# A change to a kernel

A Trainium2 kernel in raw Bass. Each change is traced through the code before it is run; then its result is given, and at the end why.

## The inputs

From the reference program:

~~~python
kernel_name = 'mk_adaln_d1_jaxref_r8_9bf67d'
~~~

The reference program's inputs, by name, type and shape:

~~~text
L0_attn_x: float32 [4, 256, 256]
L0_attn_Wq: float32 [256, 256]
L0_attn_bq: float32 [256]
L0_attn_Wk: float32 [256, 256]
L0_attn_bk: float32 [256]
L0_attn_Wv: float32 [256, 256]
L0_attn_bv: float32 [256]
L0_attn_Wo: float32 [256, 256]
L0_attn_bo: float32 [256]
L0_ffn_gate_kernel: float32 [256, 8]
L0_ffn_w0_kernel: float32 [8, 256, 512]
L0_ffn_w1_kernel: float32 [8, 256, 512]
L0_ffn_wo_kernel: float32 [8, 512, 256]
L0_c: float32 [4, 256]
L0_wmod: float32 [256, 1536]
~~~

## The kernel

This version passes the check below. Parts that the changes do not touch are left out, as marked.

~~~python
from contextlib import ExitStack
import concourse.bass as bass
from concourse import mybir
F32 = mybir.dt.float32
F32R = mybir.dt.float32r
BF16 = mybir.dt.bfloat16
I32 = mybir.dt.int32
U32 = mybir.dt.uint32
ALU = mybir.AluOpType
ACT = mybir.ActivationFunctionType
AX = mybir.AxisListType
P = 128
B, L, D = 4, 256, 256
HEADS, DH = 16, 16
NE, F = 8, 512
KC = D // P
QT = L // P
T = B * QT
NG = HEADS // 2
HR = 64
K_MAX = 3 * DH
K_SUB = K_MAX + 2
FC = F // P
NT = (2 * B * L + NE * (P - 1)) // P
TOK, E1, W2, DW = range(4)
EPS = 1e-5
def adaln_block(nc, x, wq, bq, wk, bk, wv, bv, wo, bo, gate, w0, w1, wout, cT, wmod, out):
    ctx = ExitStack()
    with ctx:
        top = [16512]
        def at(name, shape, dt, offset):
            return nc.alloc_sbuf_tensor_at(name, shape, dt, offset=offset)
        def sb(name, shape, dt):
            n = 4 if dt != BF16 else 2
            for s in shape[1:]:
                n *= s
            t = at(name, shape, dt, top[0])
            top[0] += (n + 31) // 32 * 32
            return t
        def sem(name):
            return ctx.enter_context(nc.semaphore(name))
# ... lines 42 to 81 left out
        on = at("on", [P, QT, D], F32, late + 20480)
        ohi = at("ohi", [P, KC, L], F32R, late + 22528)
        olo = at("olo", [P, KC, L], F32R, late + 24576)
        rden = sb("rden", [P, HEADS], F32)
        h2r = sb("h2r", [P, QT, D], F32)
        info = sb("info", [P, QT, 4], F32)
        pad_info = sb("pad_info", [P, 4], F32)
        h2T = sb("h2T", [P, KC, L], F32)
        iota8 = sb("iota8", [P, NE], F32)
        region = sb("region", [P, NE], F32)
        steps = sb("steps", [P, NE], F32)
        ones8 = sb("ones8", [P, NE], F32)
        tile_no = sb("tile_no", [P, NT], F32)
        tile_row = sb("tile_row", [P, NT], F32)
        token = sb("token", [P, T], F32)
        pad_row = sb("pad_row", [P, 1], F32)
        upper = sb("upper", [P, P], BF16)
        ones_bf = sb("ones_bf", [P, P], BF16)
        lg = sb("lg", [P, QT, NE], F32)
# ... lines 101 to 107 left out
        picked = sb("picked", [P, T, NE], BF16)
        pos = sb("pos", [P, QT, NE], F32)
        slotf = sb("slotf", [P, QT, 2], F32)
        slot = sb("slot", [P, QT, 2], U32)
        count = sb("count", [P, NE], F32)
        tiles = sb("tiles", [P, NE], F32)
        tend = sb("tend", [P, NE], F32)
# ... lines 115 to 117 left out
        pick = sb("pick", [P, NT, NE], F32)
        prod = sb("prod", [P, NT, NE], F32)
        texp = sb("texp", [P, NT], F32)
        tbase = sb("tbase", [P, NT], F32)
        tcount = sb("tcount", [P, NT], F32)
        trow = sb("trow", [P, NT], F32)
        valid = sb("valid", [P, NT], F32)
        gidx = sb("gidx", [P, NT], U32)
        texp_i = sb("texp_i", [P, NT], I32)
        gcur = [sb(f"gcur{i}", [P, 1], U32) for i in range(2)]
        ecur = [sb(f"ecur{i}", [P, 1], F32) for i in range(2)]
        tok = [sb(f"tok{i}", [P, 1], U32) for i in range(2)]
        wgt = [sb(f"wgt{i}", [P, 1], F32) for i in range(2)]
        wtmp = [sb(f"wtmp{i}", [P, 1], F32) for i in range(2)]
        tokg = [sb(f"tokg{i}", [P, 1], U32) for i in range(2)]
        inf = [sb(f"inf{i}", [P, 4], F32) for i in range(2)]
        xg = [sb(f"xg{i}", [P, D], F32) for i in range(2)]
        xT = [sb(f"xT{i}", [P, KC, P], F32) for i in range(2)]
        act0 = [sb(f"act0{i}", [P, F], F32) for i in range(2)]
        inter = [sb(f"inter{i}", [P, F], F32) for i in range(2)]
        iT = [sb(f"iT{i}", [P, FC, P], F32) for i in range(2)]
        ys = [sb(f"ys{i}", [P, D], F32) for i in range(2)]
        acc = sb("acc", [P, T, D], F32)
        assert top[0] <= nc.sbuf_usable_end, top[0]
        ps_s = [ctx.enter_context(nc.psum_tensor(f"ps_s{i}", [P, 2, L], F32)) for i in range(2)]
        ps_t = [ctx.enter_context(nc.psum_tensor(f"ps_t{i}", [P, 2, QT * L], F32)) for i in range(2)]
        ps_pv = ctx.enter_context(nc.psum_tensor("ps_pv", [P, 2, L], F32))
        ps_w = ctx.enter_context(nc.psum_tensor("ps_w", [P, 512], F32))
# ... lines 146 to 149 left out
        ps_x = ps_w[:, 0:KC * P].rearrange("p (k t) -> p k t", k=KC)
        ps_i = ps_pv[:].rearrange("p a b -> p (a b)")
        ps_y = [ps_s[i][:, 0, :] for i in range(2)]
        info_d = nc.dram_tensor("routed", (NE * B * L + P, 4), F32, kind="Internal").ap()
        h2_d = nc.dram_tensor("h2_rows", (B * L + P, D), F32, kind="Internal").ap()
        acc_d = nc.dram_tensor("mixture_sums", (B * L + P, D), F32, kind="Internal").ap()
        scratch = nc.dram_tensor("qk_scratch", (B, 4, D, L), F32, kind="Internal").ap()
        mod_d = nc.dram_tensor("mod_scratch", (4, B, D), F32, kind="Internal").ap()
# ... lines 158 to 206 left out
        wo_ps = sem("wo_ps")
# ... lines 208 to 212 left out
        pad_out = sem("pad_out")
# ... lines 214 to 224 left out
        slot_ok = sem("slot_ok")
        routed = sem("routed")
        count_ps = sem("count_ps")
        plan_ok = sem("plan_ok")
# ... lines 229 to 232 left out
        act0_ok = sem("act0_ok")
        inter_ok = sem("inter_ok")
        i_ps = sem("i_ps")
        cur_ok = sem("cur_ok")
        tokg_ok = sem("tokg_ok")
        inf_in = [sem(f"inf_in{i}") for i in range(2)]
        h2_out = sem("h2_out")
        zeros_out = sem("zeros_out")
        pool_waited = sem("pool_waited")
        tok_ok = sem("tok_ok")
        wtmp_ok = sem("wtmp_ok")
        pos_ok = sem("pos_ok")
        iT_ok = sem("iT_ok")
        y_ps = sem("y_ps")
        wgt_ok = sem("wgt_ok")
        ys_ok = sem("ys_ok")
# ... lines 249 to 252 left out
        def landed(b):
            return 64 * (b // 2 + 1)
        block = ctx.enter_context(nc.Block())
        @block.sync
        def _(sp):
            def rows(w):
                return w.rearrange("(k p) n -> p k n", p=P)
# ... lines 260 to 274 left out
            sp.dma_start(acc_d.rearrange("(t p) d -> p t d", p=P),
                         h2T[:, 0, :].unsqueeze(1).broadcast_to([P, T + 1, D])).then_inc(pad_out, 16)
            sp.dma_start(h2_d[B * L:B * L + P], h2T[:, 0, :]).then_inc(pad_out, 16)
            n = (NE * B * L + P) * 4 // P
            sp.dma_start(info_d.rearrange("(p r) c -> p (r c)", p=P),
                         h2T[:].rearrange("p k t -> p (k t)")[:, 0:n]).then_inc(zeros_out, 16)
            sp.wait_ge(zeros_out, 16)
            sp.dma_start(info_d[NE * B * L:NE * B * L + P], pad_info[:]).then_inc(pad_out, 16)
            sp.wait_ge(mrow_ok, 3)
            for i, (r, c) in ((GA, (32, 0)), (SBI, (32, D)), (CB1, (64, 0)), (GB, (64, D))):
                sp.dma_start(mod_d[i], mrow[r:r + B, c:c + D]).then_inc(mod_out, 16)
# ... lines 286 to 306 left out
            def maxima(b):
                p = b % 2
                sp.wait_ge(mhi_ok, b + 1)
                sp.wait_ge(mlo_ok, b + 1)
                for hp in range(2):
                    for i in range(2):
                        r = HR * hp + K_MAX + i
                        sp.dma_start(qs[r:r + 1, p, :, :].bitcast(F32),
                                     mneg[NG * hp:NG * hp + NG, i, :].bitcast(F32)).then_inc(m_in[p], 16)
            def experts(first, n):
                for e in range(first, first + n):
                    for i, w in enumerate((w0, w1)):
                        sp.dma_start(w01[:, e, :, F * i:F * i + F], rows(w[e])).then_inc(w01_in, 16)
# ... lines 320 to 329 left out
            for e in range(NE):
                sp.dma_start(wex[:, e], wout[e].rearrange("(m p) d -> p m d", p=P)).then_inc(wex_in, 16)
            sp.wait_ge(y_added[0], 16 * ((NT + 1) // 2))
            sp.wait_ge(y_added[1], 16 * (NT // 2))
            for b in range(B):
                sp.dma_start(acc[:, QT * b:QT * b + QT, :],
                             acc_d[L * b:L * b + L].rearrange("(t p) d -> p t d", p=P)).then_inc(acc_in[b], 16)
            for b in range(B):
                sp.wait_ge(res_ok, b + 1)
# ... lines 339 to 342 left out
        def _(pool):
            chain = [0]
            def link(ins):
                chain[0] += 1
                ins.then_inc(pool_chain, 1)
                pool.wait_ge(pool_chain, chain[0])
            link(nc.gpsimd.memset(ident[:], 0.0))
            nc.gpsimd.affine_select(out=ident[:], in_=ident[:], compare_op=ALU.not_equal, fill=1.0, base=0,
                                    pattern=[[-1, P]], channel_multiplier=1).then_inc(ident_ok, 1)
            link(nc.gpsimd.memset(mhalf[:], -0.5))
            nc.gpsimd.memset(va[:], 1.0).then_inc(ones_ok, 1)
            for p in range(2):
                nc.gpsimd.memset(ks[:, p].bitcast(F32), 1.0).then_inc(ones_ok, 1)
            for t, pattern, base, mult in ((iota8[:], [[1, NE]], 0, 0), (region[:], [[B * L, NE]], 0, 0),
                                           (steps[:], [[P, NE]], 0, 0), (tile_no[:], [[1, NT]], 0, 0),
                                           (tile_row[:], [[P, NT]], 0, 1), (token[:], [[P, T]], 0, 1),
                                           (pad_row[:], [[0, 1]], NE * B * L, 1)):
                nc.gpsimd.iota(t, pattern, base=base, channel_multiplier=mult, allow_small_or_imprecise_dtypes=True)
            link(nc.gpsimd.memset(upper[:], 1.0))
            nc.gpsimd.affine_select(out=upper[:], in_=upper[:], compare_op=ALU.is_gt, fill=0.0, base=0,
                                    pattern=[[1, P]], channel_multiplier=-1)
            nc.gpsimd.memset(ones8[:], 1.0)
            nc.gpsimd.memset(ones_bf[:], 1.0).then_inc(const_ok, 1)
            link(nc.gpsimd.memset(pad_info[:], 0.0))
            nc.gpsimd.iota(pad_info[:, TOK:TOK + 1], [[0, 1]], base=B * L, channel_multiplier=1,
                           allow_small_or_imprecise_dtypes=True).then_inc(pad_ok, 1)
            nc.gpsimd.memset(h2T[:], 0.0).then_inc(pad_ok, 1)
            def rsqrt(ln, b):
                pool.wait_ge(var_ok, B * ln + b + 1)
                s = slice(QT * b, QT * b + QT)
                nc.gpsimd.tensor_tensor(rstd[:, ln, s], veps[:, ln, s], mhalf[:], ALU.pow).then_inc(rstd_ok, 1)
            for b in range(B):
                rsqrt(0, b)
            pool.wait_ge(gates_in, 64)
            pool.wait_ge(small_in, 80)
            for b in range(B):
                link(nc.gpsimd.tensor_tensor(gbo[:], bo_b[:], gates[:, GA, b, :], ALU.mult))
                pool.wait_ge(h1n_ok, b + 1)
                for t in range(QT):
                    last = nc.gpsimd.tensor_tensor(xs[:, QT * b + t, :], xs[:, QT * b + t, :], gbo[:], ALU.add)
                    link(last)
                pool.sem_inc(xb_ok, 1)
            def modulate(b):
                rsqrt(1, b)
                pool.wait_ge(h2n_ok, b + 1)
                h = h2r[:]
                for i, op in ((CB1, ALU.mult), (SBI, ALU.add)):
                    g = gates[:, i, b, :].unsqueeze(1).broadcast_to([P, QT, D])
                    last = nc.gpsimd.tensor_tensor(h, h, g, op)
                    if op == ALU.mult:
                        link(last)
                last.then_inc(h2_ok, 1)
                pool.wait_ge(h2_ok, b + 1)
                pool.dma_start(h2_d[L * b:L * b + L].rearrange("(t p) d -> p t d", p=P), h).then_inc(h2_out, 16)
            def route(b):
                pool.wait_ge(slot_ok, b + 1)
                if b == 0:
                    pool.wait_ge(pad_out, 48)
                for t in range(QT):
                    for c in range(2):
                        nc.gpsimd.indirect_dma_start(
                            out=info_d, out_offset=bass.IndirectOffsetOnAxis(ap=slot[:, t, c:c + 1], axis=0),
                            in_=info[:, t, :], in_offset=None).then_inc(routed, 16)
            for b in range(B):
                modulate(b)
                route(b)
            def apart():
                pool.sem_inc(pool_waited, 1)
            def fetch(j, par):
                nc.gpsimd.tensor_copy(gcur[par][:], gidx[:, bass.ds(j, 1)]).then_inc(cur_ok, 1)
                nc.gpsimd.tensor_copy(ecur[par][:], texp[:, bass.ds(j, 1)]).then_inc(cur_ok, 1)
                pool.wait_ge(cur_ok, 2 * j + 2)
                apart()
                nc.gpsimd.indirect_dma_start(
                    out=inf[par][:], out_offset=None, in_=info_d,
                    in_offset=bass.IndirectOffsetOnAxis(ap=gcur[par][:], axis=0)).then_inc(inf_in[par], 16)
            def gather(i, par, wait=True):
                j = 2 * i + par
                pool.wait_ge(inf_in[par], 16 * i + 16)
                apart()
                nc.gpsimd.tensor_copy(tokg[par][:], inf[par][:, TOK:TOK + 1]).then_inc(tokg_ok, 1)
                pool.wait_ge(tokg_ok, j + 1)
                if wait:
                    pool.wait_ge(x_ps, j - 1)
                apart()
                nc.gpsimd.indirect_dma_start(
                    out=xg[par][:], out_offset=None, in_=h2_d,
                    in_offset=bass.IndirectOffsetOnAxis(ap=tokg[par][:], axis=0)).then_inc(xg_in[par], 16)
            def weigh(i, par):
                j = 2 * i + par
                g = inf[par]
                nc.gpsimd.tensor_copy(tok[par][:], g[:, TOK:TOK + 1]).then_inc(tok_ok, 1)
                nc.gpsimd.tensor_scalar(wtmp[par][:], g[:, E1:E1 + 1], ecur[par][:], g[:, DW:DW + 1],
                                        ALU.is_equal, ALU.mult).then_inc(wtmp_ok, 1)
                pool.wait_ge(wtmp_ok, j + 1)
                apart()
                nc.gpsimd.tensor_tensor(wgt[par][:], wtmp[par][:], g[:, W2:W2 + 1], ALU.add).then_inc(wgt_ok, 1)
            def add_rows(i, par):
                j = 2 * i + par
                pool.wait_ge(ys_ok, j + 3)
                pool.wait_ge(tok_ok, j + 1)
                if not isinstance(i, int) or i + par:
                    pool.wait_ge(y_added[1 - par], 16 * i + 16 * par)
                apart()
                nc.gpsimd.indirect_dma_start(
                    out=acc_d, out_offset=bass.IndirectOffsetOnAxis(ap=tok[par][:], axis=0),
                    in_=ys[par][:], in_offset=None, compute_op=ALU.add).then_inc(y_added[par], 16)
            pool.wait_ge(routed, 64 * B)
            pool.wait_ge(h2_out, 16 * B)
            pool.wait_ge(plan_ok, 1)
            fetch(0, 0)
            fetch(1, 1)
            gather(0, 0, wait=False)
            gather(0, 1, wait=False)
            weigh(0, 0)
            fetch(2, 0)
            n = (NT - 3) // 2
            def two_tiles(i):
                for par in range(2):
                    gather(i + 1, par)
                    add_rows(i, par)
                    weigh(i + par, 1 - par)
                    fetch(2 * i + par + 3, 1 - par)
            two_tiles(0)
            with pool.Fori(1, n) as i:
                two_tiles(i)
            gather(n + 1, 0)
            add_rows(n, 0)
            weigh(n, 1)
            add_rows(n, 1)
            weigh(n + 1, 0)
            add_rows(n + 1, 0)
        @block.scalar
        def _(act):
            act.wait_ge(c_in, 16)
            nc.scalar.activation(sc[:], cT_sb[:], ACT.Silu).then_inc(silu_ok, 1)
            def project(b):
                act.wait_ge(hT_ps, b + 1)
                act.wait_ge(modT_ok, 1)
                if b:
                    act.wait_ge(h_ok, b)
                for k in range(KC):
                    nc.scalar.activation(hT[:, k, :], ps_wk[:, k, :], ACT.Identity, scale=modT[:, 2 + k, b:b + 1],
                                         bias=modT[:, k, b:b + 1]).then_inc(hT_ok, 1)
                act.wait_ge(small_in, 80)
                for i, (done, ready) in enumerate(((q_ps, qhi_ok), (k_ps, khi_ok))):
                    act.wait_ge(done, b + 1)
                    if b:
                        act.wait_ge(qk_out[(b - 1) % 2], landed(b - 1))
                    for m in range(KC):
                        last = nc.scalar.activation(qk[:, 2 * i, m, :], ps_qk[i][:, m, :], ACT.Identity,
                                                    bias=bqk[:, i, m:m + 1])
                    last.then_inc(ready, 1)
            def maxima(b):
                act.wait_ge(mT_ps, b + 1)
                if b:
                    act.wait_ge(m_in[(b - 1) % 2], landed(b - 1))
                nc.scalar.activation(mneg[:, 0, :], ps_w[0:HEADS, 0:L], ACT.Copy, scale=-1.0).then_inc(mhi_ok, 1)
            def exponentials(b, g):
                u = NG * b + g
                act.wait_ge(t_ps, u + 1)
                if u >= 4:
                    act.wait_ge(pv_ps, u // 2 - 1)
                nc.scalar.activation(probs[:, g % 4], ps_t[g % 2][:], ACT.Exp, scale=1.0 / DH).then_inc(exp_ok, 1)
            def keep_o(b, half):
                act.wait_ge(pv_ps, 4 * b + 2 * half + 2)
                if b:
                    act.wait_ge(tr1_ps, QT * b)
                nc.scalar.activation(oT[:, 2 * half:2 * half + 2, :], ps_pv[:], ACT.Copy).then_inc(oT_ok, 1)
            def split_o(b):
                act.wait_ge(tr2_ps, b + 1)
                if b:
                    act.wait_ge(wo_ps, b)
                nc.scalar.activation(ohi[:], ps_wk, ACT.Copy).then_inc(ohi_ok, 1)
            def keep_h2T(b):
                act.wait_ge(h2T_ps, b + 1)
                if b:
                    act.wait_ge(lg_ps, b)
                else:
                    act.wait_ge(pad_out, 48)
                nc.scalar.activation(h2T[:], ps_wk, ACT.Copy).then_inc(h2T_ok, 1)
            def exp_gap(b):
                act.wait_ge(dlt_ok, b + 1)
                nc.scalar.activation(edlt[:], dlt[:], ACT.Exp).then_inc(edlt_ok, 1)
# ... lines 527 to 550 left out
            def keep_x(i, par):
                j = 2 * i + par
                act.wait_ge(x_ps, j + 1)
                nc.scalar.activation(xT[par][:], ps_x, ACT.Copy).then_inc(xT_ok, 1)
            def silu(i, par):
                j = 2 * i + par
                act.wait_ge(hid_ps, j + 1)
                act.wait_ge(inter_ok, j + 1)
                nc.scalar.activation(act0[par][:], ps_h[par][:, 0, :], ACT.Silu).then_inc(act0_ok, 1)
            def scale_y(i, par):
                j = 2 * i + par
                act.wait_ge(y_ps, j + 1)
                act.wait_ge(wgt_ok, j + 1)
                if not isinstance(i, int) or i:
                    act.wait_ge(y_added[par], 16 * i)
                nc.scalar.activation(ys[par][:], ps_y[par], ACT.Copy, scale=wgt[par][:]).then_inc(ys_ok, 1)
            act.sem_inc(ys_ok, 2)
            keep_x(0, 0)
            keep_x(0, 1)
            silu(0, 0)
            n = (NT - 3) // 2
            def two_tiles(i):
                for par in range(2):
                    silu(i + par, 1 - par)
                    scale_y(i, par)
                    keep_x(i + 1, par)
# ... lines 577 to 586 left out
        def _(dve):
            chain = [0]
            def link(ins):
                chain[0] += 1
                ins.then_inc(dve_chain, 1)
                dve.wait_ge(dve_chain, chain[0])
            def variance(ln, b):
                for t in range(QT):
                    link(nc.vector.bn_stats(stats[:, t, :], xs[:, QT * b + t, :]))
                    link(nc.vector.bn_aggr(mv[:, ln, QT * b + t, :], stats[:, t, :]))
                nc.vector.tensor_scalar(veps[:, ln, QT * b:QT * b + QT], mv[:, ln, QT * b:QT * b + QT, 1],
                                        EPS, None, ALU.add).then_inc(var_ok, 1)
            def normalise(b):
                dve.wait_ge(rstd_ok, b + 1)
                if b:
                    dve.wait_ge(hT_ps, b)
                for t in range(QT):
                    i = QT * b + t
                    last = nc.vector.tensor_scalar(h1n[:, t, :], xs[:, i, :], mv[:, 0, i, 0:1], rstd[:, 0, i:i + 1],
                                                   ALU.subtract, ALU.mult)
                last.then_inc(h1n_ok, 1)
# ... lines 608 to 630 left out
            def row_max(b, u):
                hp, qt, gg = u % 2, u // 8, u // 2 % 4
                dve.wait_ge(s_ps, 16 * b + u + 1)
                nc.vector.reduce_max(mx[:, b % 2, qt, NG * hp + 2 * gg:NG * hp + 2 * gg + 2], ps_s[hp][:],
                                     AX.X).then_inc(mx_ok, 1)
            def maxima(b):
                dve.wait_ge(mhi_ok, b + 1)
                nc.vector.scalar_tensor_tensor(out=mneg[:, 1, :], in0=ps_w[0:HEADS, 0:L], scalar=-1.0,
                                               in1=mneg[:, 0, :].bitcast(F32), op0=ALU.mult,
                                               op1=ALU.subtract).then_inc(mlo_ok, 1)
            def divide(b, qt):
                o = ps_w[:].rearrange("p (h c) -> p h c", h=HEADS)
                dve.wait_ge(tr1_ps, QT * b + qt + 1)
                link(nc.vector.reciprocal(rden[:], o[:, :, DH]))
                nc.vector.tensor_tensor(on[:, qt, :].rearrange("p (h d) -> p h d", h=HEADS), o[:, :, 0:DH],
                                        rden[:].unsqueeze(2).broadcast_to([P, HEADS, DH]),
                                        ALU.mult).then_inc(on_ok, 1)
            def split_o(b):
                dve.wait_ge(ohi_ok, b + 1)
                nc.vector.tensor_tensor(olo[:], ps_wk, ohi[:].bitcast(F32), ALU.subtract).then_inc(olo_ok, 1)
            def residual(b):
                dve.wait_ge(wo_ps, b + 1)
                dve.wait_ge(xb_ok, b + 1)
                ga = gates[:, GA, b, :].unsqueeze(1).broadcast_to([P, QT, D])
                link(nc.vector.tensor_tensor(on[:], ps_wk, ga, ALU.mult))
                s = xs[:, QT * b:QT * b + QT, :]
                nc.vector.tensor_tensor(s, on[:], s, ALU.add).then_inc(x2_ok, 1)
                dve.wait_ge(x2_ok, b + 1)
                variance(1, b)
            def normalise2(b):
                dve.wait_ge(rstd_ok, B + b + 1)
                if b:
                    dve.wait_ge(h2_out, 16 * b)
                    dve.wait_ge(h2T_ps, b)
                for t in range(QT):
                    i = QT * b + t
                    last = nc.vector.tensor_scalar(h2r[:, t, :], xs[:, i, :], mv[:, 1, i, 0:1], rstd[:, 1, i:i + 1],
                                                   ALU.subtract, ALU.mult)
                last.then_inc(h2n_ok, 1)
            def choose(b):
# ... lines 671 to 674 left out
                for t in range(QT):
                    link(nc.vector.max(m8[:, t, :], lg[:, t, :]))
                    link(nc.vector.max_index(i8[:, t, :], m8[:, t, :], lg[:, t, :]))
                nc.vector.tensor_tensor(dlt[:], m8[:, :, 1], m8[:, :, 0], ALU.subtract).then_inc(dlt_ok, 1)
                link(nc.vector.tensor_copy(e12[:], i8[:, :, 0:2]))
                for t in range(QT):
# ... lines 681 to 683 left out
                nc.vector.tensor_tensor(picked[:, QT * b:QT * b + QT, :], hot[:, :, 0, :], hot[:, :, 1, :],
                                        ALU.add).then_inc(picked_ok, 1)
            def weigh(b):
                dve.wait_ge(edlt_ok, b + 1)
                if b:
                    dve.wait_ge(routed, 64 * b)
                nc.vector.tensor_copy(info[:, :, TOK], token[:, QT * b:QT * b + QT])
                nc.vector.tensor_copy(info[:, :, E1], e12[:, :, 0])
                link(nc.vector.tensor_scalar(wsum[:], edlt[:], 1.0, None, ALU.add))
                link(nc.vector.reciprocal(wsum[:], wsum[:]))
                link(nc.vector.tensor_tensor(info[:, :, W2], edlt[:], wsum[:], ALU.mult))
                link(nc.vector.tensor_tensor(info[:, :, DW], wsum[:], info[:, :, W2], ALU.subtract))
            def place(b):
                dve.wait_ge(rank_ps, b + 1)
                nc.vector.tensor_tensor(pos[:], ps_w[:, 0:QT * NE].rearrange("p (t e) -> p t e", t=QT),
                                        region[:].unsqueeze(1).broadcast_to([P, QT, NE]), ALU.add).then_inc(pos_ok, 1)
                dve.wait_ge(pos_ok, b + 1)
                for t in range(QT):
                    link(nc.vector.tensor_tensor(hot[:, t], hot[:, t], pos[:, t, :].unsqueeze(1).broadcast_to([P, 2, NE]),
                                                 ALU.mult))
                link(nc.vector.tensor_reduce(slotf[:], hot[:], AX.X, ALU.add))
                nc.vector.tensor_copy(slot[:], slotf[:]).then_inc(slot_ok, 1)
            def plan():
                def per_tile(t):
                    return t[:].unsqueeze(2).broadcast_to([P, NT, NE])
                def per_expert(t, n=NT):
                    return t[:].unsqueeze(1).broadcast_to([P, n, NE])
                dve.wait_ge(count_ps, 1)
                link(nc.vector.tensor_copy(count[:], ps_w[:, 0:NE]))
                link(nc.vector.tensor_tensor(prod[:, 0:NE, :], count[:].unsqueeze(2).broadcast_to([P, NE, NE]),
                                             per_expert(steps, NE), ALU.is_gt))
                link(nc.vector.tensor_reduce(tiles[:], prod[:, 0:NE, :], AX.X, ALU.add))
                link(nc.vector.tensor_tensor_scan(tend[:], ones8[:], tiles[:], 0.0, ALU.mult, ALU.add))
                link(nc.vector.tensor_tensor(tbeg[:], tend[:], tiles[:], ALU.subtract))
                link(nc.vector.tensor_tensor(prod[:], per_expert(tend), per_tile(tile_no), ALU.is_le))
                link(nc.vector.tensor_reduce(texp[:], prod[:], AX.X, ALU.add))
                link(nc.vector.tensor_scalar(texp[:], texp[:], NE - 1.0, None, ALU.min))
                link(nc.vector.tensor_copy(texp_i[:], texp[:]))
                link(nc.vector.tensor_tensor(pick[:], per_expert(iota8), per_tile(texp), ALU.is_equal))
                link(nc.vector.tensor_tensor(prod[:], pick[:], per_expert(tbeg), ALU.mult))
                link(nc.vector.tensor_reduce(tbase[:], prod[:], AX.X, ALU.add))
                link(nc.vector.tensor_tensor(prod[:], pick[:], per_expert(count), ALU.mult))
                link(nc.vector.tensor_reduce(tcount[:], prod[:], AX.X, ALU.add))
                link(nc.vector.scalar_tensor_tensor(out=trow[:], in0=tbase[:], scalar=-float(P), in1=tile_row[:],
                                                    op0=ALU.mult, op1=ALU.add))
                link(nc.vector.tensor_tensor(valid[:], trow[:], tcount[:], ALU.is_lt))
                link(nc.vector.scalar_tensor_tensor(out=trow[:], in0=texp[:], scalar=float(B * L), in1=trow[:],
                                                    op0=ALU.mult, op1=ALU.add))
                link(nc.vector.scalar_tensor_tensor(out=trow[:], in0=trow[:], scalar=pad_row[:], in1=valid[:],
                                                    op0=ALU.subtract, op1=ALU.mult))
                nc.vector.tensor_scalar(gidx[:], trow[:], pad_row[:], None, ALU.add).then_inc(plan_ok, 1)
            dve.wait_ge(x_in[0], 16)
            variance(0, 0)
            dve.wait_ge(mod_ps, 1)
# ... lines 738 to 745 left out
            for r, c in ((32, 0), (64, D)):
# ... lines 747 to 750 left out
                nc.vector.scalar_tensor_tensor(out=g, in0=s, scalar=-1.0, in1=a, op0=ALU.add,
                                               op1=ALU.mult).then_inc(mrow_ok, 1)
            dve.wait_ge(modT_ps, 1)
            nc.vector.tensor_copy(modT[:, 0:2, :], ps_w[:, 0:2 * B].rearrange("p (j b) -> p j b", j=2))
            nc.vector.tensor_scalar(modT[:, 2:4, :], ps_w[:, 2 * B:4 * B].rearrange("p (j b) -> p j b", j=2),
                                    1.0, None, ALU.add).then_inc(modT_ok, 1)
            normalise(0)
            dve.wait_ge(wraw_in, 64)
            for s in (slice(0, 3), slice(3, 4)):
                link(nc.vector.tensor_copy(whi[:, s], w_raw[:, s]))
                nc.vector.tensor_tensor(wlo[:, s], w_raw[:, s], whi[:, s].bitcast(F32),
                                        ALU.subtract).then_inc(wsplit_ok, 1)
            project(0)
            for b in range(1, B):
# ... lines 765 to 806 left out
            weigh(B - 1)
            place(B - 1)
            plan()
            def gate_up(i, par):
                j = 2 * i + par
                dve.wait_ge(act0_ok, j + 1)
                nc.vector.tensor_tensor(inter[par][:], ps_h[par][:, 1, :], act0[par][:], ALU.mult).then_inc(inter_ok, 1)
            def keep_i(i, par):
                j = 2 * i + par
                dve.wait_ge(i_ps, j + 1)
                nc.vector.tensor_copy(iT[par][:].rearrange("p m t -> p (m t)"), ps_i).then_inc(iT_ok, 1)
# ... lines 818 to 825 left out
            for b in range(B):
                a = acc[:, QT * b:QT * b + QT, :]
                dve.wait_ge(acc_in[b], 16)
                link(nc.vector.tensor_tensor(a, a, gates[:, GB, b, :].unsqueeze(1).broadcast_to([P, QT, D]), ALU.mult))
                nc.vector.tensor_tensor(a, a, xs[:, QT * b:QT * b + QT, :], ALU.add).then_inc(res_ok, 1)
        @block.tensor
        def _(pe):
            w_reader = [None]
            def take_w():
                if w_reader[0]:
                    pe.wait_ge(*w_reader[0])
            def three(out, stat, mov, first, last):
                for i, (s, m) in enumerate(((stat[0], mov[0]), (stat[0], mov[1]), (stat[1], mov[0]))):
                    ins = nc.tensor.matmul(out, s, m, start=first and i == 0, stop=last and i == 2)
                return ins
# ... lines 841 to 868 left out
            def score(b, u):
                p, hp, qt, gg = b % 2, u % 2, u // 8, u // 2 % 4
                if u == 0:
                    pe.wait_ge(stack_in[p], 12 * 16 * (b // 2 + 1))
                if 16 * b + u >= 2:
                    pe.wait_ge(mx_ok, 16 * b + u - 1)
                r = HR * hp
                for i in range(2):
                    g = 2 * gg + i
                    last = nc.tensor.matmul(ps_s[hp][:, i, :], qs[r:r + K_MAX, p, g, P * qt:P * qt + P],
                                            ks[r:r + K_MAX, p, g, :], start=True, stop=True)
                last.then_inc(s_ps, 1)
            def maxima(b):
                pe.wait_ge(mx_ok, 16 * (b + 1))
                take_w()
                for qt in range(QT):
                    last = nc.tensor.transpose(ps_w[0:HEADS, P * qt:P * qt + P], mx[:, b % 2, qt, :], ident[:])
                last.then_inc(mT_ps, 1)
                w_reader[0] = (mlo_ok, b + 1)
# ... lines 888 to 903 left out
            def weighted(b, n):
                pe.wait_ge(exp_ok, NG * b + 2 * n + 2)
                if n % 2 == 0 and 4 * b + n:
                    pe.wait_ge(oT_ok, 2 * b + n // 2)
                for kc in range(QT):
                    for h in range(4 * n, 4 * n + 4):
                        r = 32 * (h % 4)
                        last = nc.tensor.matmul(ps_pv[r:r + 32, n % 2, :], va[:, b % 3, kc, h, :],
                                                probs[:, h // 2 % 4, h % 2, L * kc:L * kc + L],
                                                start=kc == 0, stop=kc == QT - 1)
                last.then_inc(pv_ps, 1)
            def o_rows(b, qt):
                pe.wait_ge(oT_ok, 2 * (b + 1))
                take_w()
                for n in range(HEADS // 4):
                    last = nc.tensor.transpose(ps_w[:, P * n:P * n + P], oT[:, n, P * qt:P * qt + P], ident[:])
                last.then_inc(tr1_ps, 1)
                w_reader[0] = (on_ok, QT * b + qt + 1)
            def o_columns(b):
                pe.wait_ge(on_ok, QT * (b + 1))
                take_w()
                for k in range(KC):
                    for qt in range(QT):
                        last = nc.tensor.transpose(ps_wk[:, k, P * qt:P * qt + P], on[:, qt, P * k:P * k + P], ident[:])
                last.then_inc(tr2_ps, 1)
                w_reader[0] = (olo_ok, b + 1)
            def project_o(b):
                pe.wait_ge(olo_ok, b + 1)
                take_w()
                pe.wait_ge(wsplit_ok, 2)
                for qt in range(QT):
                    for k in range(KC):
                        c = slice(P * qt, P * qt + P)
                        last = three(ps_wk[:, qt, :], (ohi[:, k, c], olo[:, k, c]),
                                     (whi[:, 3, k, :], wlo[:, 3, k, :]), k == 0, k == KC - 1)
                last.then_inc(wo_ps, 1)
                w_reader[0] = (x2_ok, b + 1)
            def h2_columns(b):
                pe.wait_ge(h2_ok, b + 1)
                take_w()
                for k in range(KC):
                    for t in range(QT):
                        last = nc.tensor.transpose(ps_wk[:, k, P * t:P * t + P], h2r[:, t, P * k:P * k + P], ident[:])
                last.then_inc(h2T_ps, 1)
                w_reader[0] = (h2T_ok, b + 1)
            def logits(b):
                take_w()
                for t in range(QT):
                    for k in range(KC):
                        last = nc.tensor.matmul(ps_w[:, NE * t:NE * t + NE], h2T[:, k, P * t:P * t + P],
                                                gate_sb[:, k, :], start=k == 0, stop=k == KC - 1)
                last.then_inc(lg_ps, 1)
                w_reader[0] = (lg_ok, b + 1)
            def ranks(b):
                pe.wait_ge(picked_ok, b + 1)
                pe.wait_ge(const_ok, 1)
                take_w()
                for t in range(QT):
                    i = QT * b + t
                    for n in range(i + 1):
                        last = nc.tensor.matmul(ps_w[:, NE * t:NE * t + NE], upper[:] if n == i else ones_bf[:],
                                                picked[:, n, :], start=n == 0, stop=n == i)
                last.then_inc(rank_ps, 1)
                w_reader[0] = (pos_ok, b + 1)
# ... lines 968 to 1026 left out
            def columns_x(i, par):
                j = 2 * i + par
                pe.wait_ge(xg_in[par], 16 * i + 16)
                pe.wait_ge(xT_ok, j)
                for k in range(KC):
                    last = nc.tensor.transpose(ps_x[:, k, :], xg[par][:, P * k:P * k + P], ident[:])
                last.then_inc(x_ps, 1)
            def expert(i, par):
                return pe.value_load(texp_i[0:1, bass.ds(2 * i + par, 1)], min_val=0, max_val=NE - 1)
            def hidden(i, par):
                j = 2 * i + par
                e = expert(i, par)
                pe.wait_ge(xT_ok, j + 1)
                pe.wait_ge(inter_ok, j + 1)
                for n in range(2):
                    for k in range(KC):
                        last = nc.tensor.matmul(ps_h[par][:, n, :], xT[par][:, k, :],
                                                w01[:, bass.ds(e, 1), k, F * n:F * n + F],
                                                start=k == 0, stop=k == KC - 1)
                last.then_inc(hid_ps, 1)
            def columns_i(i, par):
                j = 2 * i + par
                pe.wait_ge(inter_ok, j + 3)
                pe.wait_ge(iT_ok, j + 1)
                for m in range(FC):
                    last = nc.tensor.transpose(ps_i[:, P * m:P * m + P], inter[par][:, P * m:P * m + P], ident[:])
                last.then_inc(i_ps, 1)
            def down(i, par):
                j = 2 * i + par
                e = expert(i, par)
                pe.wait_ge(iT_ok, j + 2)
                pe.wait_ge(ys_ok, j + 1)
                for m in range(FC):
                    last = nc.tensor.matmul(ps_y[par], iT[par][:, m, :], wex[:, bass.ds(e, 1), m, :],
                                            start=m == 0, stop=m == FC - 1)
                last.then_inc(y_ps, 1)
# ... lines 1063 to 1085 left out
def kernel(**inputs):
# ... lines 1087 to 1098 left out
    for n in names:
        a = np.ascontiguousarray(given[n])
        arrays[n] = a
        args.append(nc.dram_tensor(n, a.shape, mybir.dt.from_np(a.dtype), kind="ExternalInput").ap())
    out = nc.dram_tensor("out", (B, L, D), F32, kind="ExternalOutput").ap()
# ... lines 1104 to 1107 left out
~~~

## The check

Each version is built for the chip and then run in the instruction-level simulator with its race detector on. The run must end, and the outputs must be finite and agree with the reference within bounds. A version can fail by a data race, a semaphore race, a deadlock, NaN or inf, wrong values, a read of memory that it has not written, or a refusal by the build. The simulator fills memory that was never written with NaN and refuses most reads of bytes that still belong to an earlier tile. The race detector takes semaphore waits and drains, with what follows from them, as order. Queue order serves between TensorE's matmuls and transposes, except in the row-tile case below; on another engine it does not order a compute instruction's write after an earlier compute instruction's read, whatever the distance. It also counts as data races, when nothing orders them, two engines on one PSUM bank and 32-partition quadrant, reads included; two matmuls from different row tiles of one tiling mode into one bank and quadrant; and two Pool instructions in which different Q7 cores both read or both write the same 16 partitions, the cores being counted from each operand's start partition. A wait on an engine's compute instruction covers its earlier compute instructions. Most reads of SBUF or PSUM bytes last written under another tensor's name are refused, padding included.

## Change 1, to the kernel above

~~~diff
--- before.py
+++ after.py
@@ -22,6 +22,7 @@
 K_SUB = K_MAX + 2
 FC = F // P
 NT = (2 * B * L + NE * (P - 1)) // P
+NB = NE * B * L // P + 1
 TOK, E1, W2, DW = range(4)
 EPS = 1e-5
 def adaln_block(nc, x, wq, bq, wk, bk, wv, bv, wo, bo, gate, w0, w1, wout, cT, wmod, out):
@@ -85,16 +86,15 @@
         rden = sb("rden", [P, HEADS], F32)
         h2r = sb("h2r", [P, QT, D], F32)
         info = sb("info", [P, QT, 4], F32)
-        pad_info = sb("pad_info", [P, 4], F32)
+        pad_info = sb("pad_info", [P, NB, 4], F32)
         h2T = sb("h2T", [P, KC, L], F32)
         iota8 = sb("iota8", [P, NE], F32)
         region = sb("region", [P, NE], F32)
         steps = sb("steps", [P, NE], F32)
         ones8 = sb("ones8", [P, NE], F32)
         tile_no = sb("tile_no", [P, NT], F32)
-        tile_row = sb("tile_row", [P, NT], F32)
+        block_expert = sb("block_expert", [P, NB], F32)
         token = sb("token", [P, T], F32)
-        pad_row = sb("pad_row", [P, 1], F32)
         upper = sb("upper", [P, P], BF16)
         ones_bf = sb("ones_bf", [P, P], BF16)
         lg = sb("lg", [P, QT, NE], F32)
@@ -108,6 +108,9 @@
         picked = sb("picked", [P, T, NE], BF16)
         pos = sb("pos", [P, QT, NE], F32)
         slotf = sb("slotf", [P, QT, 2], F32)
+        slot_n = sb("slot_n", [P, QT, 2], U32)
+        slot_b = sb("slot_b", [P, QT, 2], U32)
+        slot_p = sb("slot_p", [P, QT, 2], U32)
         slot = sb("slot", [P, QT, 2], U32)
         count = sb("count", [P, NE], F32)
         tiles = sb("tiles", [P, NE], F32)
@@ -119,18 +122,14 @@
         prod = sb("prod", [P, NT, NE], F32)
         texp = sb("texp", [P, NT], F32)
         tbase = sb("tbase", [P, NT], F32)
-        tcount = sb("tcount", [P, NT], F32)
-        trow = sb("trow", [P, NT], F32)
-        valid = sb("valid", [P, NT], F32)
-        gidx = sb("gidx", [P, NT], U32)
+        tblock = sb("tblock", [P, NT], F32)
+        tblock_i = sb("tblock_i", [P, NT], I32)
         texp_i = sb("texp_i", [P, NT], I32)
-        gcur = [sb(f"gcur{i}", [P, 1], U32) for i in range(2)]
-        ecur = [sb(f"ecur{i}", [P, 1], F32) for i in range(2)]
-        tok = [sb(f"tok{i}", [P, 1], U32) for i in range(2)]
-        wgt = [sb(f"wgt{i}", [P, 1], F32) for i in range(2)]
-        wtmp = [sb(f"wtmp{i}", [P, 1], F32) for i in range(2)]
+        entries = sb("entries", [P, NB, 4], F32)
+        tok = sb("tok", [P, NB], U32)
+        wgt = sb("wgt", [P, NB], F32)
         tokg = [sb(f"tokg{i}", [P, 1], U32) for i in range(2)]
-        inf = [sb(f"inf{i}", [P, 4], F32) for i in range(2)]
+        toka = [sb(f"toka{i}", [P, 1], U32) for i in range(2)]
         xg = [sb(f"xg{i}", [P, D], F32) for i in range(2)]
         xT = [sb(f"xT{i}", [P, KC, P], F32) for i in range(2)]
         act0 = [sb(f"act0{i}", [P, F], F32) for i in range(2)]
@@ -150,7 +149,7 @@
         ps_x = ps_w[:, 0:KC * P].rearrange("p (k t) -> p k t", k=KC)
         ps_i = ps_pv[:].rearrange("p a b -> p (a b)")
         ps_y = [ps_s[i][:, 0, :] for i in range(2)]
-        info_d = nc.dram_tensor("routed", (NE * B * L + P, 4), F32, kind="Internal").ap()
+        info_d = nc.dram_tensor("routed", (P * NB, 4), F32, kind="Internal").ap()
         h2_d = nc.dram_tensor("h2_rows", (B * L + P, D), F32, kind="Internal").ap()
         acc_d = nc.dram_tensor("mixture_sums", (B * L + P, D), F32, kind="Internal").ap()
         scratch = nc.dram_tensor("qk_scratch", (B, 4, D, L), F32, kind="Internal").ap()
@@ -233,14 +232,12 @@
         act0_ok = sem("act0_ok")
         inter_ok = sem("inter_ok")
         i_ps = sem("i_ps")
-        cur_ok = sem("cur_ok")
         tokg_ok = sem("tokg_ok")
-        inf_in = [sem(f"inf_in{i}") for i in range(2)]
+        toka_ok = sem("toka_ok")
+        entries_in = sem("entries_in")
         h2_out = sem("h2_out")
-        zeros_out = sem("zeros_out")
         pool_waited = sem("pool_waited")
         tok_ok = sem("tok_ok")
-        wtmp_ok = sem("wtmp_ok")
         pos_ok = sem("pos_ok")
         iT_ok = sem("iT_ok")
         y_ps = sem("y_ps")
@@ -275,11 +272,7 @@
             sp.dma_start(acc_d.rearrange("(t p) d -> p t d", p=P),
                          h2T[:, 0, :].unsqueeze(1).broadcast_to([P, T + 1, D])).then_inc(pad_out, 16)
             sp.dma_start(h2_d[B * L:B * L + P], h2T[:, 0, :]).then_inc(pad_out, 16)
-            n = (NE * B * L + P) * 4 // P
-            sp.dma_start(info_d.rearrange("(p r) c -> p (r c)", p=P),
-                         h2T[:].rearrange("p k t -> p (k t)")[:, 0:n]).then_inc(zeros_out, 16)
-            sp.wait_ge(zeros_out, 16)
-            sp.dma_start(info_d[NE * B * L:NE * B * L + P], pad_info[:]).then_inc(pad_out, 16)
+            sp.dma_start(info_d.rearrange("(p r) c -> p r c", p=P), pad_info[:]).then_inc(pad_out, 16)
             sp.wait_ge(mrow_ok, 3)
             for i, (r, c) in ((GA, (32, 0)), (SBI, (32, D)), (CB1, (64, 0)), (GB, (64, D))):
                 sp.dma_start(mod_d[i], mrow[r:r + B, c:c + D]).then_inc(mod_out, 16)
@@ -355,16 +348,17 @@
                 nc.gpsimd.memset(ks[:, p].bitcast(F32), 1.0).then_inc(ones_ok, 1)
             for t, pattern, base, mult in ((iota8[:], [[1, NE]], 0, 0), (region[:], [[B * L, NE]], 0, 0),
                                            (steps[:], [[P, NE]], 0, 0), (tile_no[:], [[1, NT]], 0, 0),
-                                           (tile_row[:], [[P, NT]], 0, 1), (token[:], [[P, T]], 0, 1),
-                                           (pad_row[:], [[0, 1]], NE * B * L, 1)):
+                                           (token[:], [[P, T]], 0, 1),
+                                           (block_expert[:, 0:NB - 1], [[1, NE], [0, T]], 0, 0)):
                 nc.gpsimd.iota(t, pattern, base=base, channel_multiplier=mult, allow_small_or_imprecise_dtypes=True)
             link(nc.gpsimd.memset(upper[:], 1.0))
             nc.gpsimd.affine_select(out=upper[:], in_=upper[:], compare_op=ALU.is_gt, fill=0.0, base=0,
                                     pattern=[[1, P]], channel_multiplier=-1)
+            nc.gpsimd.memset(block_expert[:, NB - 1:NB], -1.0)
             nc.gpsimd.memset(ones8[:], 1.0)
             nc.gpsimd.memset(ones_bf[:], 1.0).then_inc(const_ok, 1)
             link(nc.gpsimd.memset(pad_info[:], 0.0))
-            nc.gpsimd.iota(pad_info[:, TOK:TOK + 1], [[0, 1]], base=B * L, channel_multiplier=1,
+            nc.gpsimd.iota(pad_info[:, :, TOK], [[0, NB]], base=B * L, channel_multiplier=1,
                            allow_small_or_imprecise_dtypes=True).then_inc(pad_ok, 1)
             nc.gpsimd.memset(h2T[:], 0.0).then_inc(pad_ok, 1)
             def rsqrt(ln, b):
@@ -408,70 +402,55 @@
                 route(b)
             def apart():
                 pool.sem_inc(pool_waited, 1)
-            def fetch(j, par):
-                nc.gpsimd.tensor_copy(gcur[par][:], gidx[:, bass.ds(j, 1)]).then_inc(cur_ok, 1)
-                nc.gpsimd.tensor_copy(ecur[par][:], texp[:, bass.ds(j, 1)]).then_inc(cur_ok, 1)
-                pool.wait_ge(cur_ok, 2 * j + 2)
-                apart()
-                nc.gpsimd.indirect_dma_start(
-                    out=inf[par][:], out_offset=None, in_=info_d,
-                    in_offset=bass.IndirectOffsetOnAxis(ap=gcur[par][:], axis=0)).then_inc(inf_in[par], 16)
             def gather(i, par, wait=True):
                 j = 2 * i + par
-                pool.wait_ge(inf_in[par], 16 * i + 16)
-                apart()
-                nc.gpsimd.tensor_copy(tokg[par][:], inf[par][:, TOK:TOK + 1]).then_inc(tokg_ok, 1)
-                pool.wait_ge(tokg_ok, j + 1)
+                blk = pool.value_load(tblock_i[0:1, bass.ds(j, 1)], min_val=0, max_val=NB - 1)
                 if wait:
                     pool.wait_ge(x_ps, j - 1)
+                    apart()
+                nc.gpsimd.tensor_copy(tokg[par][:], tok[:, bass.ds(blk, 1)]).then_inc(tokg_ok, 1)
+                pool.wait_ge(tokg_ok, j + 1)
                 apart()
                 nc.gpsimd.indirect_dma_start(
                     out=xg[par][:], out_offset=None, in_=h2_d,
                     in_offset=bass.IndirectOffsetOnAxis(ap=tokg[par][:], axis=0)).then_inc(xg_in[par], 16)
-            def weigh(i, par):
-                j = 2 * i + par
-                g = inf[par]
-                nc.gpsimd.tensor_copy(tok[par][:], g[:, TOK:TOK + 1]).then_inc(tok_ok, 1)
-                nc.gpsimd.tensor_scalar(wtmp[par][:], g[:, E1:E1 + 1], ecur[par][:], g[:, DW:DW + 1],
-                                        ALU.is_equal, ALU.mult).then_inc(wtmp_ok, 1)
-                pool.wait_ge(wtmp_ok, j + 1)
-                apart()
-                nc.gpsimd.tensor_tensor(wgt[par][:], wtmp[par][:], g[:, W2:W2 + 1], ALU.add).then_inc(wgt_ok, 1)
             def add_rows(i, par):
                 j = 2 * i + par
-                pool.wait_ge(ys_ok, j + 3)
-                pool.wait_ge(tok_ok, j + 1)
+                blk = pool.value_load(tblock_i[0:1, bass.ds(j, 1)], min_val=0, max_val=NB - 1)
                 if not isinstance(i, int) or i + par:
                     pool.wait_ge(y_added[1 - par], 16 * i + 16 * par)
+                    apart()
+                nc.gpsimd.tensor_copy(toka[par][:], tok[:, bass.ds(blk, 1)]).then_inc(toka_ok, 1)
+                pool.wait_ge(toka_ok, j + 1)
+                pool.wait_ge(ys_ok, j + 3)
                 apart()
                 nc.gpsimd.indirect_dma_start(
-                    out=acc_d, out_offset=bass.IndirectOffsetOnAxis(ap=tok[par][:], axis=0),
+                    out=acc_d, out_offset=bass.IndirectOffsetOnAxis(ap=toka[par][:], axis=0),
                     in_=ys[par][:], in_offset=None, compute_op=ALU.add).then_inc(y_added[par], 16)
             pool.wait_ge(routed, 64 * B)
+            pool.wait_ge(wo_ps, B)
+            pool.dma_start(entries[:], info_d.rearrange("(p r) c -> p r c", p=P)).then_inc(entries_in, 16)
             pool.wait_ge(h2_out, 16 * B)
             pool.wait_ge(plan_ok, 1)
-            fetch(0, 0)
-            fetch(1, 1)
+            pool.wait_ge(tok_ok, 1)
             gather(0, 0, wait=False)
             gather(0, 1, wait=False)
-            weigh(0, 0)
-            fetch(2, 0)
+            gather(1, 0)
             n = (NT - 3) // 2
             def two_tiles(i):
-                for par in range(2):
-                    gather(i + 1, par)
-                    add_rows(i, par)
-                    weigh(i + par, 1 - par)
-                    fetch(2 * i + par + 3, 1 - par)
+                gather(i + 1, 1)
+                add_rows(i, 0)
+                gather(i + 2, 0)
+                add_rows(i, 1)
             two_tiles(0)
-            with pool.Fori(1, n) as i:
+            with pool.Fori(1, n - 1) as i:
                 two_tiles(i)
+            gather(n, 1)
+            add_rows(n - 1, 0)
             gather(n + 1, 0)
-            add_rows(n, 0)
-            weigh(n, 1)
-            add_rows(n, 1)
-            weigh(n + 1, 0)
-            add_rows(n + 1, 0)
+            add_rows(n - 1, 1)
+            for j in range(2 * n, NT):
+                add_rows(j // 2, j % 2)
         @block.scalar
         def _(act):
             act.wait_ge(c_in, 16)
@@ -559,12 +538,14 @@
                 nc.scalar.activation(act0[par][:], ps_h[par][:, 0, :], ACT.Silu).then_inc(act0_ok, 1)
             def scale_y(i, par):
                 j = 2 * i + par
+                blk = act.value_load(tblock_i[0:1, bass.ds(j, 1)], min_val=0, max_val=NB - 1)
                 act.wait_ge(y_ps, j + 1)
-                act.wait_ge(wgt_ok, j + 1)
                 if not isinstance(i, int) or i:
                     act.wait_ge(y_added[par], 16 * i)
-                nc.scalar.activation(ys[par][:], ps_y[par], ACT.Copy, scale=wgt[par][:]).then_inc(ys_ok, 1)
+                nc.scalar.activation(ys[par][:], ps_y[par], ACT.Copy, scale=wgt[:, bass.ds(blk, 1)]).then_inc(ys_ok, 1)
             act.sem_inc(ys_ok, 2)
+            act.wait_ge(plan_ok, 1)
+            act.wait_ge(wgt_ok, 1)
             keep_x(0, 0)
             keep_x(0, 1)
             silu(0, 0)
@@ -702,7 +683,11 @@
                     link(nc.vector.tensor_tensor(hot[:, t], hot[:, t], pos[:, t, :].unsqueeze(1).broadcast_to([P, 2, NE]),
                                                  ALU.mult))
                 link(nc.vector.tensor_reduce(slotf[:], hot[:], AX.X, ALU.add))
-                nc.vector.tensor_copy(slot[:], slotf[:]).then_inc(slot_ok, 1)
+                link(nc.vector.tensor_copy(slot_n[:], slotf[:]))
+                link(nc.vector.tensor_scalar(slot_b[:], slot_n[:], 7, None, ALU.logical_shift_right))
+                link(nc.vector.tensor_scalar(slot_p[:], slot_n[:], P - 1, None, ALU.bitwise_and))
+                nc.vector.scalar_tensor_tensor(out=slot[:], in0=slot_p[:], scalar=float(NB), in1=slot_b[:],
+                                               op0=ALU.mult, op1=ALU.add).then_inc(slot_ok, 1)
             def plan():
                 def per_tile(t):
                     return t[:].unsqueeze(2).broadcast_to([P, NT, NE])
@@ -722,16 +707,16 @@
                 link(nc.vector.tensor_tensor(pick[:], per_expert(iota8), per_tile(texp), ALU.is_equal))
                 link(nc.vector.tensor_tensor(prod[:], pick[:], per_expert(tbeg), ALU.mult))
                 link(nc.vector.tensor_reduce(tbase[:], prod[:], AX.X, ALU.add))
-                link(nc.vector.tensor_tensor(prod[:], pick[:], per_expert(count), ALU.mult))
-                link(nc.vector.tensor_reduce(tcount[:], prod[:], AX.X, ALU.add))
-                link(nc.vector.scalar_tensor_tensor(out=trow[:], in0=tbase[:], scalar=-float(P), in1=tile_row[:],
+                link(nc.vector.tensor_tensor(tblock[:], tile_no[:], tbase[:], ALU.subtract))
+                link(nc.vector.scalar_tensor_tensor(out=tblock[:], in0=texp[:], scalar=float(T), in1=tblock[:],
                                                     op0=ALU.mult, op1=ALU.add))
-                link(nc.vector.tensor_tensor(valid[:], trow[:], tcount[:], ALU.is_lt))
-                link(nc.vector.scalar_tensor_tensor(out=trow[:], in0=texp[:], scalar=float(B * L), in1=trow[:],
-                                                    op0=ALU.mult, op1=ALU.add))
-                link(nc.vector.scalar_tensor_tensor(out=trow[:], in0=trow[:], scalar=pad_row[:], in1=valid[:],
-                                                    op0=ALU.subtract, op1=ALU.mult))
-                nc.vector.tensor_scalar(gidx[:], trow[:], pad_row[:], None, ALU.add).then_inc(plan_ok, 1)
+                nc.vector.tensor_scalar(tblock_i[:], tblock[:], NB - 1.0, None, ALU.min).then_inc(plan_ok, 1)
+            def weigh_all():
+                dve.wait_ge(entries_in, 16)
+                nc.vector.tensor_copy(tok[:], entries[:, :, TOK]).then_inc(tok_ok, 1)
+                link(nc.vector.tensor_tensor(wgt[:], entries[:, :, E1], block_expert[:], ALU.is_equal))
+                link(nc.vector.tensor_tensor(wgt[:], wgt[:], entries[:, :, DW], ALU.mult))
+                nc.vector.tensor_tensor(wgt[:], wgt[:], entries[:, :, W2], ALU.add).then_inc(wgt_ok, 1)
             dve.wait_ge(x_in[0], 16)
             variance(0, 0)
             dve.wait_ge(mod_ps, 1)
@@ -807,6 +792,7 @@
             weigh(B - 1)
             place(B - 1)
             plan()
+            weigh_all()
             def gate_up(i, par):
                 j = 2 * i + par
                 dve.wait_ge(act0_ok, j + 1)
~~~

### Trace

1. Hunks in order.
- `NB = NE * B * L // P + 1` = 65; `T` = 8, `NT` = 23, `n` = 10.
- `pad_info` grows to [P, 65, 4]; `block_expert` replaces `tile_row` and `pad_row`.
- New U32 `slot_n`, `slot_b`, `slot_p`.
- New `tblock`, `tblock_i`, `entries`, `tok`, `wgt` [P, 65], `toka`; the per-tile `inf`, `gcur`, `ecur`, `wtmp` go.
- `info_d` becomes (8320, 4), the same size.
- Semaphores: `toka_ok`, `entries_in` new; `cur_ok`, `inf_in`, `zeros_out`, `wtmp_ok` gone.
- SP: one DMA `pad_info` to `info_d`, on `pad_out`.
- Pool constants: iota and memset of `block_expert`, wider iota of `pad_info`.
- Pool loop: `fetch`, `weigh` removed; `gather`, `add_rows` rewritten and reordered; load of `entries`.
- ACT `scale_y`: `value_load`, `scale=wgt[:, bass.ds(blk, 1)]`, two waits before the loop.
- DVE `place`, `plan`, new `weigh_all`.

2. Space. Added per partition: `pad_info` 1056, `entries` 1056, three [P, 65] tiles 288 each, three slot tiles 32 each, less the removed tiles: about 2.5 KiB. The total cannot be formed, since lines 42 to 81 are left out.

3. `pad_out` count. Three DMAs remain: `acc_d`, `h2_d`, `info_d`, 48 in all, matching `wait_ge(pad_out, 48)` in `route(0)` and `keep_h2T(0)`. The SP wait on `pad_ok` lies in lines left out. Every row of `info_d` is written with `TOK` = 1024 + p and zeros; `route(0)` scatters only after 48.

4. Slot arithmetic. Slot s = 1024e + rank, at most 8191. `slot_b` = s >> 7 = 8e + rank // 128, `slot_p` = s & 127, `slot` = 65·`slot_p` + `slot_b`. For e = 3, rank = 200: s = 3272, block 25, partition 72, row 4705 = 72·65 + 25, which `"(p r) c -> p r c"` reads as `entries[72, 25]`. The largest row is 127·65 + 63 = 8318, inside 8320 and exact in fp32. Shift and AND have U32 in and out. Each step before the last is `link`ed; `slot` is rewritten after `routed >= 64 * b` in `weigh(b)`, as the printed tail `weigh(B - 1)`, `place(B - 1)` orders them.

5. Plan. `tblock` = 8·`texp` + j − `tbeg[texp]`. For a tile past the last, `texp` is clamped to 7 and the block is 56 + j − `tbeg[7]`: at least 56 + `tiles[7]`, so an empty block, clamped to 64. Empty rows have `DW` = `W2` = 0, hence weight 0, and token 1024 + p, inside the 1152 rows of `h2_d` and unique per DMA. `block_expert[:, b]` = b // 8 from `[[1, NE], [0, T]]`; column 64 is −1. The iota and memset touch disjoint columns and precede the increment of `const_ok`.

6. `entries`. Loaded after `routed >= 64 * B`; read after `entries_in >= 16`. `tok` and `wgt` are written once and read after `tok_ok >= 1` (Pool) and `wgt_ok >= 1` (ACT). `value_load` of `tblock_i` follows `plan_ok >= 1` on both engines. `wo_ps >= B` is met long before.

7. New Pool order, G for gather and A for `add_rows`, by tile j: G0 G1 G2, then `two_tiles(0)`: G3 A0 G4 A1; i = 1: G5 A2 G6 A3; i = 8: G19 A16 G20 A17; tail G21 A18 G22 A19 A20 A21 A22. Gathers are 0 to 22 and adds 0 to 22, each once and in order, so `tokg_ok >= j + 1` and `toka_ok >= j + 1` name their own copies.

8. Can the earlier gathers deadlock? G(j) waits `x_ps >= j - 1`, that is `columns_x(j-2)`. G3 needs `columns_x(1)`, G4 needs `columns_x(2)`, which needs G2 and `xT_ok >= 2`. The PE order is left out. The old order was G2 A0 G3 A1, so G(j) came before A(j−2), now before A(j−3). PE reaches `columns_x(j-2)` at worst after `down(j-3)`, which waits `ys_ok >= j - 2`, `scale_y(j-5)`, which waits for A(j−7). ACT's `keep_x(j-3)` follows `scale_y(j-5)`. All these adds are issued before G(j), so no cycle follows from the printed waits.

9. `tokg[par]` and `xg[par]` reuse. The copy in G(j) overwrites indices read by the DMA of G(j−2). `pool.wait_ge(x_ps, j - 1)` now precedes the copy, and `columns_x(j-2)` waited `xg_in[par]`, the completion of that DMA. The same wait covers PE's read of `xg[par]`.

10. `toka[par]` reuse. A(j) waits `y_added[1 - par] >= 16 * i + 16 * par`: for A2 `y_added[1] >= 16`, A1 done; A1 was issued after `y_added[0] >= 16`, A0 done, a wait on Pool's own stream. So the DMA of A(j−2) has finished before the copy, and accumulates stay serial. `ys_ok >= j + 3` still precedes the scatter.

11. Semaphore ordering: waits that went with the removed blocks. `xg_in[par]`: PE waits 16i + 16; the next increment comes from G(j+2), issued after `x_ps >= j + 1`, thus after that wait. `y_added[par]`: ACT waits `16 * i` in `scale_y(j)`; the next increment is A(j), issued after `ys_ok >= j + 3`. Pool waits on `y_added[1 - par]` in A(j) before issuing A(j+1). All three are ordered.

12. The removed `act.wait_ge(wgt_ok, j + 1)`: what else did it order? `ys[par]` is guarded by `y_added[par]`, `ps_y[par]` by `y_ps` and `ys_ok`. The removed `inf_in` wait ordered only `inf`. With `wgt` constant in the loop, no write after a read remains.

13. DVE neighbours. `weigh_all` follows `plan`; its first copy and the `is_equal` write different tiles and only read `entries`. `tile_no` was already read in `plan` after `count_ps`. `block_expert` is covered through `ranks` waiting `const_ok`, then `rank_ps` in `place`. The first loop write to `ps_x` is still behind `xg_in`, which follows `plan_ok`, which follows the read of `ps_w[:, 0:NE]`.

14. Operand legality. `scale=wgt[:, bass.ds(blk, 1)]` is a [P, 1] fp32 SBUF pointer at a register offset. The Trainium skill, on the page "ScalarE: Activation LUTs", allows scale as a per-partition pointer; on a register-held address for that pointer the Trainium skill does not say. The Pool copies from `tok[:, bass.ds(blk, 1)]` are U32 to U32 over all 128 partitions from partition 0, values below 2^24. `value_load` on Pool and ACT is a sequencer read; unrolled calls number 15 on Pool, and the register budget is builder behaviour that the printed lines do not settle. The `scalar_tensor_tensor` on U32 tiles uses arithmetic ops only, converted to fp32.

15. Weighing. No race, count mismatch, cycle or wrong index follows from the printed lines. The open risks are refusals by the build: the dynamic `scale` pointer, register use, the integer immediates of shift and AND, and space. The riskiest new access is the rewrite of `tokg[par]` under the earlier gather, closed by `pool.wait_ge(x_ps, j - 1)` placed ahead of the copy. The forecast is a pass, with a refusal by the build as the next likeliest outcome.

Verdict before the run: it passes the check (chance of passing: 57 in 100).

### Result

The version passed the check.

## Why change 1 passed

A near version failed with a data race:

~~~text
RaceCondition: Single-core race (core 0)
WRITE(tokg0_132) without proper synchronization with prior op READ(tokg0_132) that updates xg_in0 to 16, but this WRITE only waited on xg_in0 >= 0.
Prior Instruction I-514 :  PL DMACopy out=[dt.float32@xg0_136_set:[[256, 128], [1, 256]]] in=[dt.float32@h2_rows_set:[[256, 1152], [1, 256]], dt.uint32@tokg0_132_set:[[1, 128], [1, 1]], R[Pool_last_index_512]] queue=qPoolDynamic mode=Copy oob_is_err=True cce_op=AluOpType.bypass single_packet=False ant_dge_precooked=False  update:S[xg_in0]+=16
[cut]
~~~

From that version to this one:

~~~diff
--- before.py
+++ after.py
@@ -406,8 +406,9 @@
                 j = 2 * i + par
                 blk = pool.value_load(tblock_i[0:1, bass.ds(j, 1)], min_val=0, max_val=NB - 1)
+                if wait:
+                    pool.wait_ge(x_ps, j - 1)
+                    apart()
                 nc.gpsimd.tensor_copy(tokg[par][:], tok[:, bass.ds(blk, 1)]).then_inc(tokg_ok, 1)
                 pool.wait_ge(tokg_ok, j + 1)
-                if wait:
-                    pool.wait_ge(x_ps, j - 1)
                 apart()
                 nc.gpsimd.indirect_dma_start(
~~~

The easiest place to break was the reuse of `tokg[par]`. The indirect DMA of tile j − 2 reads its indices from it, and the copy for tile j rewrites it. In the passing version `pool.wait_ge(x_ps, j - 1)` stands ahead of the copy. That count means `columns_x(j-2)` has run, and it waited for `xg_in[par]`, the completion of that DMA.

The near version kept the wait behind the copy. The message names the pair: a WRITE of `tokg0_132` against I-514, the gather into `xg0_136` that raises `xg_in0` to 16, with only `xg_in0 >= 0` waited. That is the copy in `gather(1, 0)` (tile 2) against the gather of tile 0.

The rule comes from the check and the message: on an engine other than TensorE, the engine's queue order does not put a compute instruction's write after an earlier compute instruction's read, nor, as here, after the index read of a DMA issued before it; semaphore waits and drains, with what follows from them, give that order.

The old kernel also had copy before wait. For tile 2 the removed `inf_in[par]` wait likely protected it: `fetch(2, 0)` was issued on the Pool queue after `gather(0, 0)`, and the checker likely took the later DMA's completion as covering the earlier read. The Trainium skill, on the page "DMA: Bandwidth & Descriptors", says that within one queue of one SDMA engine a later descriptor's completion implies earlier reads finished. Effect on a chip: not run.

The trace in hindsight. The forecast was right. Step 9 decided it, naming the wait that separates the two versions.

Step 12 is false in "The removed `inf_in` wait ordered only `inf`": it also likely ordered the rewrite of `tokg[0]` for tile 2, as the near version's race suggests. Step 14 is false in "unrolled calls number 15 on Pool": 3 + 4 + 4 + 7 = 18, of which 14 lie outside the `Fori` body. Step 2's "about 2.5 KiB" is slightly high: 3328 bytes added less 928 removed is 2400 bytes, about 2.3 KiB.

Steps 2, 3, 4 and 8 rested on left-out lines: the space total, the `pad_ok` wait, the DVE order and the PE and ACT loop order. The pass settles these for the check, and shows that the build accepts the register-offset `scale`, the integer immediates and the register use.

To carry over. When a change removes a DMA-completion wait from a loop that reuses an index tile of an indirect DMA, check that the rewrite of that tile still comes after a wait or an explicit drain that covers the earlier DMA's completion, be it, as likely with the removed `inf_in` wait, through a later DMA on the same queue; a wait placed only before the next DMA is too late.
